# A change to a kernel

A Trainium2 kernel in raw Bass. Each change is traced through the code before it is run; then its result is given, and at the end why.

## The inputs

From the reference program:

~~~python
kernel_name = 'mk_seq_postln_d2_jaxref_r8_9dad73'
~~~

The reference program's inputs, by name, type and shape:

~~~text
L0_attn_query: float32 [2, 1024, 128]
L0_attn_Wq: float32 [16, 128, 64]
L0_attn_Wk: float32 [16, 128, 64]
L0_attn_Wv: float32 [16, 128, 64]
L0_attn_Wp: float32 [1024, 128]
L0_attn_bp: float32 [128]
L0_ffn_ln_gamma: float32 [128]
L0_ffn_ln_beta: float32 [128]
L0_ffn_fc1_q: int32 [128, 512]
L0_ffn_fc1_scales: float32 [1, 512]
L0_ffn_fc1_bias: float32 [512]
L0_ffn_fc2_q: int32 [512, 128]
L0_ffn_fc2_scales: float32 [4, 128]
L0_ffn_fc2_bias: float32 [128]
L1_attn_wq: float32 [128, 128]
L1_attn_wk: float32 [128, 128]
L1_attn_wv: float32 [128, 128]
L1_attn_wo: float32 [128, 128]
L1_ffn_norm_weight: float32 [128]
L1_ffn_router_w: float32 [8, 128]
L1_ffn_sw1: float32 [128, 512]
L1_ffn_sb1: float32 [512]
L1_ffn_sw2: float32 [512, 128]
L1_ffn_sb2: float32 [128]
L1_ffn_ew1: float32 [8, 128, 512]
L1_ffn_eb1: float32 [8, 512]
L1_ffn_ew2: float32 [8, 512, 128]
L1_ffn_eb2: float32 [8, 128]
~~~

## The kernel

This version passes the check below. Parts that the changes do not touch are left out, as marked.

~~~python
from contextlib import ExitStack
import concourse.bass as bass
from concourse import mybir
ALU = mybir.AluOpType
ACT = mybir.ActivationFunctionType
AX = mybir.AxisListType
F32 = mybir.dt.float32
F32R = mybir.dt.float32r
F16 = mybir.dt.float16
BF16 = mybir.dt.bfloat16
I32 = mybir.dt.int32
U32 = mybir.dt.uint32
P = 128
CH = 512
# ... lines 15 to 19 left out
def attend_heads(nc, a, persist):
    X, xhi, xlo, V, ident = (persist[k] for k in ("X", "xhi", "xlo", "V", "ident"))
    E = P // 2
    T, H, VW = X.shape[1], V.shape[1], V.shape[3]
    PAIRS = H // 2
    TB = T // persist["B"]
    N = TB * P
    PAIRS_ALL = PAIRS * persist["B"]
    UNITS = N // P
    SCALE = float(E) ** -0.5
    DEN = E
# ... lines 31 to 34 left out
    HB = CH // E
    V_N = T * H // HB
# ... lines 37 to 42 left out
    by_pool = [sum(len(POOL_UNITS[j]) for j in range(s + 1)) for s in range(4)]
    by_dve = [UNITS * (s + 1) - by_pool[s] for s in range(4)]
    with ExitStack() as ctx:
        sb = lambda n, s, d: ctx.enter_context(nc.sbuf_tensor(n, s, d))
        ps = lambda n: ctx.enter_context(nc.psum_tensor(n, [P, CH], F32))
        sem = lambda n: ctx.enter_context(nc.semaphore(n))
        probs = sb("probs", [P, 2, UNITS, CH], F32)
        probs_lo = sb("probs_lo", [P, 2, UNITS, CH], F16)
        ka = [sb(f"ka{i}", [P, N], F32R) for i in range(2)]
        kb = [sb(f"kb{i}", [P, N], F32R) for i in range(2)]
        qa = [sb(f"qa{i}", [P, N], F32R) for i in range(2)]
        qb = [sb(f"qb{i}", [P, N], F32R) for i in range(2)]
        t_hi = {w: sb(f"t{w}_hi", [P, N], F32R) for w in "qk"}
        t_lo = {w: sb(f"t{w}_lo", [P, N], F32R) for w in "qk"}
        v_now = [sb(f"v_now{i}", [P, UNITS, VW], F16) for i in range(2)]
        w_raw = {w: sb(f"w{w}_raw", [P, P], F32) for w in "qk"}
        w_hi = {w: sb(f"w{w}_hi", [P, P], F32R) for w in "qk"}
        w_lo = {w: sb(f"w{w}_lo", [P, P], F32R) for w in "qk"}
        o_parts = sb("o_parts", [P, 2, 4, P + 1], F32)
        o_pair, wp_pair, fq = persist["o_pair"], persist["wp_pair"], persist["ffn"]
        o_turned = sb("o_turned", [P, CH], F32)
        rden = sb("rden", [P, 4], F32)
        maxes = sb("maxes", [P, UNITS, 2], F32)
        negmax = sb("negmax", [P, 4, 4], F32R)
        bank_s = [ps(f"bank_s{i}") for i in range(2)]
        bank_m = [ps(f"bank_m{i}") for i in range(2)]
        bank_o = [ps(f"bank_o{i}") for i in range(2)]
        bank_x = [ps(f"bank_x{i}") for i in range(2)]
        ones_ready = sem("kb_ones_ready")
        staged = sem("weights_staged")
        x_filled = [sem(f"bank_x{i}_filled") for i in range(2)]
        x_taken = [sem(f"bank_x{i}_taken") for i in range(2)]
        hi_made = sem("qk_hi_ready")
        head_in = [sem(f"head{i}_in") for i in range(2)]
        tail_in = [sem(f"tail{i}_in") for i in range(2)]
        v_in = [sem(f"v_now{i}_in") for i in range(2)]
        wp_in = sem("wp_pair_in")
        row_in = [sem(f"negmax_row{i}_in") for i in range(4)]
        m_filled, m_reduced = sem("max_scores_ready"), sem("max_reduced")
        c_ready = sem("negmax_ready")
        s_filled, exp_done = sem("scores_ready"), sem("exp_done")
        lo_dve, lo_pool = sem("probs_lo_by_vector"), sem("probs_lo_by_gpsimd")
        pv_done, rden_ready, o_taken, o_added = sem("pv_done"), sem("rden_ready"), sem("o_taken"), sem("o_added")
        raw_in = sem("weights_raw_in")
        zeros, zeros_ready = sb("zeros", [P, P], F32), sem("zeros_ready")
        wstep = sem("weights_hi_staged")
        wv_raw = probs[:, 1, 0:H * E // CH, :].rearrange("p k n -> p (k n)")
# ... lines 90 to 95 stand in the diff
        zeroed, ident_ready, v_ones_ready = sem("ident_zeroed"), sem("ident_ready"), sem("v_ones_ready")
        turned, xhi_ready, xlo_ready = sem("x_turned"), sem("xhi_ready"), sem("xlo_ready")
        wvhi_ready, wvlo_ready = sem("wvhi_ready"), sem("wvlo_ready")
        v_filled, vhi_done, vlo_done = sem("v_filled"), sem("vhi_done"), sem("vlo_done")
        block = ctx.enter_context(nc.Block())
        HEAD_DMAS, TAIL_DMAS = 16 * 4, 16 * 2
        def over_steps(eng, step, before, after, stretches=((0, PAIRS_ALL - 2),)):
            def turn(i, lo):
                step(i, 2)
                step(i, 3)
                step(i + 1, 0, lo=lo)
                step(i + 1, 1, lo=lo)
            before()
            step(0, 0, first=True)
            step(0, 1, first=True)
            for lo, hi in stretches:
                with eng.Fori(lo, hi) as i:
                    turn(i, lo)
            turn(PAIRS_ALL - 2, PAIRS_ALL - 2)
            step(PAIRS_ALL - 1, 2, last=True)
            step(PAIRS_ALL - 1, 3, last=True)
            after()
        no_next = lambda i: isinstance(i, int) and i == PAIRS_ALL - 1
        def max_at(i, s, u, first, last):
            h, c = s // 2, s % 2
            j = c * UNITS + u - MAX_LAG
            if j < 0:
                return h, 2 * i + h, j + MAX_N
            return None if last and h == 1 else (1 - h, 2 * i + h + 1, j)
        x0_base = lambda i: 5 * i - 2
        x1_base = lambda i: 3 * i + 2
        X0_END = x0_base(PAIRS_ALL) - 1
        def x0_use(i, s):
            return x0_base(i) + (2 if s and no_next(i) else 3 * s)
        def part_use(k, i):
            if k == 1:
                return 2 if isinstance(i, int) and i == 0 else x0_base(i) + 2
            return x1_base(i) + (0, None, 1, 2)[k]
        @block.sync
        def _(sp):
            value = lambda v: v if isinstance(v, int) else sp.snap(v)
            def load_head(h, i, used_up=0):
# ... lines 138 to 143 left out
                rows = slice(h * E, (h + 1) * E)
                f = lambda a: a.bitcast(F32)
                for dst, src in ((ka[h][0:E, :], t_hi["k"]), (qa[h][0:E, :], t_hi["q"]), (qa[h][E:P, :], t_hi["q"]),
                                 (ka[h][E:P, :], t_lo["k"])):
                    sp.dma_start(f(dst), f(src[rows, :])).then_inc(head_in[h], 16)
                for dst, src in ((kb[h][0:E, :], t_hi["k"]), (qb[h][0:E, :], t_lo["q"])):
                    sp.dma_start(f(dst), f(src[rows, :])).then_inc(tail_in[h], 16)
            def load_row(h, c, n):
                sp.wait_ge(c_ready, n + 1)
                dst = qb[h][E:E + 1, c * CH:(c + 1) * CH].bitcast(F32).rearrange("o (p t) -> o p t", t=4)
                sp.dma_start(dst, negmax[:, 2 * h + c, :].bitcast(F32)).then_inc(row_in[2 * h + c], 16)
            def load_weights(i):
                first_head = value((i % PAIRS) * 2)
                if not (isinstance(i, int) and i == 0):
                    sp.wait_ge(staged, i)
                for w in "qk":
                    src = persist["W" + w][bass.ds(first_head, 2), :, :].rearrange("h d e -> d h e")
                    sp.dma_start(w_raw[w][:].rearrange("d (h e) -> d h e", e=E), src).then_inc(raw_in, 16)
            def load_v(h, i, used_up=0):
                at = (((i % PAIRS) * 2 + h) * T + (i // PAIRS) * TB) * VW
                if not (isinstance(used_up, int) and used_up == 0):
                    sp.wait_ge(pv_done, used_up)
                src = V[:].rearrange("p h t v -> p (h t v)")[:, bass.ds(at, UNITS * VW)]
                sp.dma_start(v_now[h][:].rearrange("p t v -> p (t v)"), src).then_inc(v_in[h], 16)
            def load_wp(i, first):
                head = value((i % PAIRS) * 2)
                if not first:
                    sp.wait_ge(x_taken[0], X0_END if no_next(i) else x0_base(i) + 5)
                rows_of = persist["Wp"].rearrange("(e h) o -> h e o", h=H)
                src = rows_of[bass.ds(head, 2), :, :]
                sp.dma_start(wp_pair[0:E, :], src[0]).then_inc(wp_in, 16)
                sp.dma_start(wp_pair[E:P, :], src[1]).then_inc(wp_in, 16)
            def before():
                x = a["L0_attn_query"].rearrange("b (t p) d -> p (b t) d", p=P)
                for g in range(T // 4):
                    sp.dma_start(X[:, 4 * g:4 * g + 4, :], x[:, 4 * g:4 * g + 4, :]).then_inc(x_in[g], 16)
                    if g == 0:
                        load_weights(0)
                load_weights(1)
# ... lines 183 to 189 stand in the diff
                    load_head(1, i, 0 if first else 32 * i)
                    if not no_next(i):
                        load_weights(i + 2)
                    load_row(0, 1, 4 * i + 1)
                if s == 1:
                    load_v(1, i, 0 if first else 16 * i)
                    load_row(1, 0, 4 * i + 2)
                if s == 2:
                    if not last:
                        load_head(0, i + 1, 32 * i + 16)
                    load_row(1, 1, 4 * i + 3)
                    load_wp(i, isinstance(i, int) and i == 0)
                if s == 3 and not last:
                    load_v(0, i + 1, 16 * i + 8)
                    load_row(0, 0, 4 * i + 4)
            def after():
                row = lambda ap: ap.rearrange("(o n) -> o n", o=1)
                F = fq["b1_rows"].shape[0] * P
                for g in range(2):
                    sp.wait_ge(v_in[g], 16 * PAIRS_ALL)
                sp.dma_start(fq["q1"], a["L0_ffn_fc1_q"]).then_inc(fq["w_in"], 16)
                sp.dma_start(fq["s1"], a["L0_ffn_fc1_scales"].broadcast_to((P, F))).then_inc(fq["w_in"], 16)
                sp.dma_start(fq["q2"], a["L0_ffn_fc2_q"].rearrange("(f p) n -> p f n", p=P)).then_inc(fq["w_in"], 16)
                sp.dma_start(fq["s2"], a["L0_ffn_fc2_scales"].rearrange("(o f) n -> o f n", o=1).broadcast_to((P, F // P, P))).then_inc(fq["w_in"], 16)
                sp.dma_start(fq["b1_rows"][:], a["L0_ffn_fc1_bias"].rearrange("(f p) -> f p", p=P)).then_inc(fq["rows_in"], 16)
                sp.dma_start(fq["affine_rows"][0:1, :], row(a["L0_ffn_ln_gamma"])).then_inc(fq["rows_in"], 16)
                sp.dma_start(fq["affine_rows"][1:2, :], row(a["L0_ffn_ln_beta"])).then_inc(fq["rows_in"], 16)
                sp.dma_start(fq["b2_row"][:], row(a["L0_ffn_fc2_bias"]).broadcast_to((P, P))).then_inc(fq["rows_in"], 16)
            over_steps(sp, step, before, after)
        @block.tensor
        def _(pe):
            def project(which, c, i, bank, use, batch):
                pe.wait_ge(staged, i + 1)
                if not (isinstance(use, int) and use == 0):
                    pe.wait_ge(x_taken[bank], use)
                col = batch * N + c * CH
                out, xs = bank_x[bank][:], slice(col, col + CH)
                nc.tensor.matmul(out, w_lo[which][:], xhi[:, xs], start=True, stop=False)
# ... lines 228 to 236 left out
            def times_v(i, s, done, upto):
                v = v_now[s // 2]
                hi_of = probs[:, s % 2].bitcast(BF16).rearrange("p k (q two) -> p k q two", two=2)
                for n in range(done, upto):
# ... lines 241 to 246 left out
                        pe.wait_ge(lo_pool, by_pool[3] * i + by_pool[s])
                        pe.wait_ge(lo_dve, by_dve[3] * i + by_dve[s])
                    qs = slice(qt * P, (qt + 1) * P)
                    acc = bank_o[qt % 2]
                    low = lambda: nc.tensor.matmul(acc[:, 0:E + 1], probs_lo[:, s % 2, kt, qs], v[:, kt, 0:E + 1],
                                                   start=False, stop=False, skip_group_check=True)
                    if kt == UNITS - 1:
                        low()
                    last = nc.tensor.matmul(acc[:, 0:2 * E + 1], hi_of[:, kt, qs, 1], v[:, kt, 0:2 * E + 1],
                                            start=(kt == 0), stop=(kt == UNITS - 1))
                    if kt < UNITS - 1:
                        low()
                    else:
                        last.then_inc(pv_done, 1)
            def turn_o(i, c, use):
                pe.wait_ge(o_added, 4 * i + c + 3)
                pe.wait_ge(x_taken[0], use)
                for t in range(4):
                    last = nc.tensor.transpose(bank_x[0][:, t * P:(t + 1) * P], o_pair[:, c, t, :], ident[:])
                last.then_inc(x_filled[0], 1)
            def times_wp(i, c, use):
                pe.wait_ge(x_taken[0], use)
                pe.wait_ge(wp_in, 32 * (i + 1))
                for t in range(4):
                    last = nc.tensor.matmul(bank_x[0][:, t * P:(t + 1) * P], o_turned[:, t * P:(t + 1) * P],
                                            wp_pair[:], start=True, stop=True)
                last.then_inc(x_filled[0], 1)
            def before():
                pe.wait_ge(ident_ready, 1)
                for g in range(T // 4):
                    pe.wait_ge(x_in[g], 16)
                    for j in range(4):
                        last = nc.tensor.transpose(bank_t[g][:, j * P:(j + 1) * P], X[:, 4 * g + j, :], ident[:])
                    last.then_inc(turned, 1)
                pe.wait_ge(xlo_ready, TB // 4)
                for w, c, bank, use in (("q", 0, 1, 0), ("q", 1, 0, 0), ("k", 0, 1, 1), ("k", 1, 0, 1)):
                    project(w, c, 0, bank, use, 0)
                pe.wait_ge(xlo_ready, T // 4)
# ... lines 285 to 292 stand in the diff
                    nc.tensor.matmul(out, xhi[:, xs], wv_hi[:, ws], start=False, stop=True).then_inc(v_filled, 1)
                    j = (n - FIRST_MAX_AT) // 2
                    if n == FIRST_MAX_AT:
# ... lines 296 to 302 stand in the diff
                    n = 32 * i + 8 * s + u
                    if not (first and s == 0 and u < 2):
                        pe.wait_ge(exp_done, n - 1)
                    ks, qs = slice(u * P, (u + 1) * P), slice(c * CH, (c + 1) * CH)
                    nc.tensor.matmul(bank_s[u % 2][:], ka[h][:, ks], qa[h][:, qs], start=True, stop=False)
                    if u == 0:
                        pe.wait_ge(row_in[s], 16 * (i + 1))
                        if s == 0 and first:
                            pe.wait_ge(ones_ready, 1)
                        if c == 0:
                            pe.wait_ge(tail_in[h], TAIL_DMAS * (i + 1))
                    nc.tensor.matmul(bank_s[u % 2][:], kb[h][0:E + 1, ks], qb[h][0:E + 1, qs], start=False, stop=True).then_inc(s_filled, 1)
                    if m := max_at(i, s, u, first, last):
                        if m[2] == 0:
                            pe.wait_ge(head_in[1 - h], HEAD_DMAS * (i + 1 + h))
                        max_scores(m[0], m[2], MAX_N * m[1] + m[2])
                    if not (first and s == 0):
                        pi, psn = (i, s - 1) if s else (i - 1, 3)
                        times_v(pi, psn, PV_TO[u - 1] if u else 0, PV_TO[u])
                    if (s, u) in PROJECT_AT and not no_next(i):
                        w, ch, k = PROJECT_AT[s, u]
                        project(w, ch, i + 1, PART_BANK[k], part_use(k, i), 0 if first else (lo + 2) // PAIRS)
                    if not first and s < 2:
                        if u == OT_AT:
                            turn_o(i - 1, s, x0_use(i, s))
                        if u == Y_AT:
                            times_wp(i - 1, s, x0_use(i, s) + 1)
            def after():
                i = PAIRS_ALL
                NF = fq["b1_rows"].shape[0]
                pe.wait_ge(fq["rows_in"], 64)
                pe.wait_ge(x_taken[1], x1_base(PAIRS_ALL - 1))
                nc.tensor.transpose(bank_x[1][:, 0:NF], fq["b1_rows"][:], ident[0:NF, 0:NF])
                nc.tensor.transpose(bank_x[1][:, NF:NF + 2], fq["affine_rows"][:], ident[0:2, 0:2]).then_inc(fq["cols_turned"], 1)
                pe.wait_ge(fq["h_done"], 1)
                for j in range(4):
                    last = nc.tensor.transpose(bank_m[0][:, j * P:(j + 1) * P], fq["h"][:, 0, j, :], ident[:])
                last.then_inc(fq["turned"], 1)
                times_v(i - 1, 3, 0, 4 * UNITS)
                pe.wait_ge(wp_in, 32 * PAIRS_ALL)
            B = persist["B"]
            over_steps(pe, step, before, after, [(max(b * PAIRS - 2, 0), (b + 1) * PAIRS - 2) for b in range(B)])
        @block.scalar
        def _(act):
            def take_part(which, c, bank, filled):
                act.wait_ge(x_filled[bank], filled)
                nc.scalar.copy(t_hi[which][:, c * CH:(c + 1) * CH], bank_x[bank][:]).then_inc(hi_made, 1)
            def take_o(i, s, qt):
                act.wait_ge(rden_ready, 16 * i + 4 * s + qt + 1)
                src = bank_o[qt % 2][:]
                out = o_parts[:, s % 2, qt, :]
                nc.scalar.activation(out, src[:, 0:P + 1], ACT.Copy, scale=rden[:, qt:qt + 1]).then_inc(o_taken, 1)
            def take_turned(filled):
                act.wait_ge(x_filled[0], filled)
                nc.scalar.copy(o_turned[:], bank_x[0][:]).then_inc(x_taken[0], 1)
            def before():
                act.dma_start(wv_raw.rearrange("d (h e) -> d h e", e=E), a["L0_attn_Wv"].rearrange("h d e -> d h e")).then_inc(wv_in, 16)
                act.dma_start(bp_rows, a["L0_attn_bp"].rearrange("(o n) -> o n", o=1).broadcast_to((P, P))).then_inc(bp_in, 16)
                for g in range(T // 4):
                    act.wait_ge(turned, g + 1)
                    nc.scalar.copy(xhi[:, g * CH:(g + 1) * CH], bank_t[g][:]).then_inc(xhi_ready, 1)
                act.wait_ge(wv_in, 16)
                nc.scalar.copy(wv_hi, wv_raw).then_inc(wvhi_ready, 1)
                for w, c, bank, filled in (("q", 0, 1, 1), ("q", 1, 0, 1), ("k", 0, 1, 2), ("k", 1, 0, 2)):
                    take_part(w, c, bank, filled)
                for n in range(V_N):
                    t, hb = n // (H // HB), n % (H // HB)
# ... lines 370 to 375 stand in the diff
                    if (s, u - 1) in PROJECT_AT and not no_next(i):
                        w, ch, k = PROJECT_AT[s, u - 1]
                        if k in (0, 2):
                            loaded, dmas = (head_in, HEAD_DMAS) if k == 0 else (tail_in, TAIL_DMAS)
                            for g in (0, 1):
                                act.wait_ge(loaded[g], dmas * (i + 1))
                        take_part(w, ch, PART_BANK[k], part_use(k, i) + 1)
                    n = 32 * i + 8 * s + u
                    act.wait_ge(s_filled, n + 1)
                    nc.scalar.activation(probs[:, c, u, :], bank_s[u % 2][:], ACT.Exp, scale=SCALE).then_inc(exp_done, 1)
                    if u == 0 and not (first and s < 2):
                        bi, bs = (i, s - 2) if s >= 2 else (i - 1, s + 2)
                        for qt in GROUPS_AT[UNITS - 1]:
                            take_o(bi, bs, qt)
                    if u and u - 1 in GROUPS_AT and not (first and s == 0):
                        bi, bs = (i, s - 1) if s else (i - 1, 3)
                        if not first:
                            act.wait_ge(o_added, 4 * i + (1 if s == 2 else s - 2))
                        for qt in GROUPS_AT[u - 1]:
                            take_o(bi, bs, qt)
                    if not first and s < 2 and u == OT_AT + 1:
                        take_turned(x0_use(i, s) + 1)
                if last and s == 2:
                    act.wait_ge(fq["eps_set"], 3)
                    for b0 in range(2):
                        root_of_input(nc, act, fq, b0)
            def after():
                i = PAIRS_ALL
                NF = fq["b1_rows"].shape[0]
                act.wait_ge(fq["cols_turned"], 1)
                nc.scalar.copy(fq["b1"][:], bank_x[1][:, 0:NF])
                nc.scalar.copy(fq["affine"][:], bank_x[1][:, NF:NF + 2]).then_inc(fq["cols_ready"], 1)
                for qt in GROUPS_AT[UNITS - 1]:
                    take_o(i - 1, 2, qt)
                act.wait_ge(fq["turned"], 1)
                act.wait_ge(fq["cols_ready"], 1)
                nc.scalar.activation(fq["h_turned"][:, 0, :], bank_m[0][:], ACT.Identity, bias=fq["affine"][:, 1:2],
                                     scale=fq["affine"][:, 0:1]).then_inc(fq["turned_taken"], 1)
                act.wait_ge(o_added, 4 * i - 2)
                for qt in range(4):
                    take_o(i - 1, 3, qt)
            over_steps(act, step, before, after)
        @block.vector
        def _(dve):
            def reduce(j, n):
                dve.wait_ge(m_filled, n + 1)
                nc.vector.tensor_reduce(maxes[:, j // 2, j % 2:j % 2 + 1], bank_m[j % 2][:], AX.X, ALU.max).then_inc(m_reduced, 1)
            def negate(h, c, j0, n, rows):
                dve.wait_ge(m_reduced, j0)
                if not (isinstance(rows, int) and rows < 4):
                    dve.wait_ge(row_in[2 * h + c], n)
                nc.vector.tensor_reduce(negmax[:, 2 * h + c, :], maxes[:, 4 * c:4 * c + 4, :], AX.X, ALU.max,
                                        negate=True).then_inc(c_ready, 1)
            def invert(i, s, qt):
                dve.wait_ge(pv_done, 16 * i + 4 * s + qt + 1)
                nc.vector.reciprocal(rden[:, qt:qt + 1], bank_o[qt % 2][:, DEN:DEN + 1]).then_inc(rden_ready, 1)
            def add_y(i, c, filled):
                dve.wait_ge(x_filled[0], filled)
                x_flat = X[:].rearrange("p t d -> p (t d)")
                at = ((i // PAIRS) * TB + 4 * c) * P
                xs = x_flat[:, bass.ds(at, CH)]
                nc.vector.tensor_tensor(xs, xs, bank_x[0][:], ALU.add).then_inc(x_taken[0], 1)
            def make_lo(which, c, bank, n, i=None):
                if i is not None:
                    for g in (0, 1):
                        dve.wait_ge(tail_in[g], TAIL_DMAS * (i + 1))
                dve.wait_ge(hi_made, n + 1)
                cs = slice(c * CH, (c + 1) * CH)
                nc.vector.tensor_tensor(t_lo[which][:, cs], bank_x[bank][:], t_hi[which][:, cs].bitcast(F32),
                                        ALU.subtract).then_inc(x_taken[bank], 1)
            def before():
                for h in range(2):
                    last = nc.vector.memset(kb[h][E:E + 1, :].bitcast(F32), 1.0)
                last.then_inc(ones_ready, 1)
                for g in range(T // 4):
                    dve.wait_ge(xhi_ready, g + 1)
                    nc.vector.tensor_tensor(xlo[:, g * CH:(g + 1) * CH], bank_t[g][:],
# ... lines 453 to 466 stand in the diff
                        if j == MAX_N // 2:
                            negate(0, 0, MAX_N // 2, 0, 0)
            def step(i, s, first=False, last=False, lo=0):
                h, c = s // 2, s % 2
                for u in range(UNITS):
                    if m := max_at(i, s, u, first, last):
                        reduce(m[2], MAX_N * m[1] + m[2])
                    if not first and s < 2 and u == Y_AT + 1:
                        add_y(i - 1, s, x0_use(i, s) + 2)
                    if (s, u - 1) in PROJECT_AT and not no_next(i):
                        w, ch, k = PROJECT_AT[s, u - 1]
                        make_lo(w, ch, PART_BANK[k], 4 * (i + 1) + k, i if k == 0 else None)
                    if u == MAX_LAG:
                        if c == 0:
                            negate(h, 1, MAX_N * (2 * i + h) + MAX_N, 16 * i, 0 if first or (isinstance(i, int) and i == 0) else 4)
                        if c == 1 and not (last and h == 1):
                            negate(1 - h, 0, MAX_N * (2 * i + h + 1) + MAX_N // 2, 16 * (i + h), 0 if first and h == 0 else 4)
                    if u not in POOL_UNITS[s]:
                        n = 32 * i + 8 * s + u
                        dve.wait_ge(exp_done, n + 1)
                        p = probs[:, c, u, :]
                        hi = p.bitcast(BF16).rearrange("p (q two) -> p q two", two=2)[:, :, 1]
                        nc.vector.tensor_tensor(probs_lo[:, c, u, :], p, hi, ALU.subtract).then_inc(lo_dve, 1)
                    if u in GROUPS_AT and not (first and s == 0):
                        bi, bs = (i, s - 1) if s else (i - 1, 3)
                        for qt in GROUPS_AT[u]:
                            invert(bi, bs, qt)
                    if last:
                        ffn_ahead(s, u)
            def ffn_ahead(s, u):
                EPS = 1e-5
                if (s, u) == (2, 5):
                    for n, v in enumerate((EPS, EPS * EPS, EPS / 4)):
                        nc.vector.memset(fq["eps"][:, n:n + 1], v).then_inc(fq["eps_set"], 1)
                    sums_of_input(nc, dve, X, fq, 0)
                if (s, u) == (2, 6):
                    sums_of_input(nc, dve, X, fq, 1)
                if (s, u) == (3, 1):
                    for g in range(2):
                        dve.wait_ge(v_in[g], 16 * PAIRS_ALL)
                if s == 3 and u in (1, 2):
                    normalise_ffn(nc, dve, X, fq, u - 1)
                if (s, u) == (3, 4):
                    dve.wait_ge(fq["w_in"], 64)
                    for w in "12":
                        nc.vector.scalar_tensor_tensor(out=fq["w" + w], in0=fq["q" + w], scalar=-128.0, in1=fq["s" + w],
                                                       op0=ALU.add, op1=ALU.mult).then_inc(fq[f"w{w}_ready"], 1)
            def after():
                i = PAIRS_ALL
                for qt in range(4):
                    invert(i - 1, 3, qt)
            over_steps(dve, step, before, after)
        @block.gpsimd
        def _(pool):
            def stage(i):
                pool.wait_ge(raw_in, 32 * i + 32)
                for w in "qk":
                    last = nc.gpsimd.tensor_tensor(w_hi[w][:], w_raw[w][:], zeros[:], ALU.add)
                last.then_inc(wstep, 1)
                pool.wait_ge(wstep, i + 1)
                for w in "qk":
                    last = nc.gpsimd.tensor_tensor(w_lo[w][:], w_raw[w][:], w_hi[w][:].bitcast(F32), ALU.subtract)
                last.then_inc(staged, 1)
            def add_o(i, s):
                pool.wait_ge(o_taken, 16 * i + 4 * s + 4)
                h, c = s // 2, s % 2
                nc.gpsimd.tensor_tensor(o_pair[:, c, :, h * E:(h + 1) * E], o_parts[:, c, :, 0:E], o_parts[:, c, :, E + 1:P + 1],
                                        ALU.add).then_inc(o_added, 1)
            def before():
                make_identity(nc, pool, ident, zeroed, ident_ready)
# ... lines 537 to 547 stand in the diff
            def step(i, s, first=False, last=False, lo=0):
                c = s % 2
                for u in range(UNITS):
                    if u in POOL_UNITS[s]:
                        n = 32 * i + 8 * s + u
                        pool.wait_ge(exp_done, n + 1)
                        p = probs[:, c, u, :]
                        hi = p.bitcast(BF16).rearrange("p (q two) -> p q two", two=2)[:, :, 1]
                        nc.gpsimd.tensor_tensor(probs_lo[:, c, u, :], p, hi, ALU.subtract).then_inc(lo_pool, 1)
                    if u == 1 and not (first and s < 2):
                        bi, bs = (i, s - 2) if s >= 2 else (i - 1, s + 2)
                        add_o(bi, bs)
                    if s == 1 and u == UNITS - 1 and not no_next(i):
                        pool.wait_ge(x_filled[1], x1_base(i) + 3)
                        stage(i + 2)
            def after():
                i = PAIRS_ALL
                add_o(i - 1, 2)
                add_o(i - 1, 3)
            over_steps(pool, step, before, after)
def quantised_ffn(nc, a, persist):
    X, ident, fq = persist["X"], persist["ident"], persist["ffn"]
    T = X.shape[1]
    CHUNKS = T // 4
    F = a["L0_ffn_fc1_q"].shape[1]
    NF = F // P
    LATE = CHUNKS // 2
    with ExitStack() as ctx:
        sb = lambda n, s, d=F32: ctx.enter_context(nc.sbuf_tensor(n, s, d))
        ps = lambda n: ctx.enter_context(nc.psum_tensor(n, [P, CH], F32))
        sem = lambda n: ctx.enter_context(nc.semaphore(n))
        w1, w2, b1, b2_row, affine = (fq[n] for n in ("w1", "w2", "b1", "b2_row", "affine"))
        h, h_turned, eps, mv, rstd = (fq[n] for n in ("h", "h_turned", "eps", "mv", "rstd"))
        o_pair, wp_pair = persist["o_pair"], persist["wp_pair"]
        o_turned = fq["o_turned"]
        quarter_b2 = sb("quarter_b2", [P, P])
        y = sb("y", [P, 2, NF, CH])
        out_stats, out_mv = sb("ln_out_stats", [P, 4, 6]), sb("ln_out_mean_var", [P, 4, 2])
# ... lines 586 to 604 left out
        def _(sp):
            for n, w in enumerate(("wq", "wk", "wv", "wo")):
# ... lines 607 to 679 left out
        def _(act):
            def take_o(c):
                act.wait_ge(o_filled, c + 1)
                nc.scalar.copy(o_turned[:, c, :], bank_z[c][:]).then_inc(o_copied, 1)
# ... lines 684 to 700 left out
            for c in range(CHUNKS):
# ... lines 702 to 706 left out
                elif c + 1 < CHUNKS:
# ... lines 708 to 713 left out
        def _(dve):
# ... lines 715 to 719 left out
            def enter(c):
                dve.wait_ge(h_done, c + 1)
                for j in range(4):
                    t = 4 * c + j
                    last = nc.vector.tensor_scalar(X[:, t, :], X[:, t, :], mv[:, c, j, 0:1], rstd[:, c, 0, j:j + 1],
                                                   ALU.subtract, ALU.mult)
# ... lines 726 to 746 left out
            def finish(c):
# ... lines 748 to 750 left out
                for j in range(4):
                    t = 4 * c + j
                    last = nc.vector.tensor_scalar(X[:, t, :], X[:, t, :], out_mv[:, j, 0:1], out_rstd[:, j:j + 1],
                                                   ALU.subtract, ALU.mult)
# ... lines 755 to 783 left out
def normalise_ffn(nc, dve, X, fq, c):
# ... lines 785 to 789 left out
    for j in range(4):
        last = nc.vector.tensor_scalar(fq["h"][:, c % 2, j, :], X[:, 4 * c + j, :], fq["mv"][:, c, j, 0:1],
                                       fq["rstd"][:, c, 1, j:j + 1], ALU.subtract, ALU.mult)
    last.then_inc(fq["h_done"], 1)
def attend_once(nc, a, persist):
    X, ident, B = persist["X"], persist["ident"], persist["B"]
    T = X.shape[1]
    TB = T // B
    N = TB * P
    S = B * N
    HALVES = N // CH
    INV_SCALE = float(P / 16) ** -0.5
    VW = 2 * P + 2
    STEPS = B * HALVES
    with ExitStack() as ctx:
        sb = lambda n, s, d=F32: ctx.enter_context(nc.sbuf_tensor(n, s, d))
        ps = lambda n: ctx.enter_context(nc.psum_tensor(n, [P, CH], F32))
        sem = lambda n: ctx.enter_context(nc.semaphore(n))
# ... lines 808 to 811 left out
        V = sb("v1_parts", [P, T, VW], F16)
        ones, row = sb("ones_square", [P, P], F32R), sb("negmax_row", [P, S], F32R)
        maxes, negmax = sb("maxes1", [P, T, HALVES]), sb("negmax1", [P, T], F32R)
        probs = sb("probs1", [P, 2, TB, CH])
# ... lines 816 to 836 left out
        exp_done, pv_done = sem("exp1_done"), sem("pv1_done")
# ... lines 838 to 847 left out
        def make_lo(unit, eng, step, kt, made):
            eng.wait_ge(exp_done, TB * step + kt + 1)
            p = probs[:, step % 2, kt, :]
            if step >= 2:
                eng.wait_ge(pv_done, 4 * (step - 1))
            unit.tensor_tensor(probs_lo[:, step % 2, kt, :], p, p.bitcast(BF16).rearrange("p (q two) -> p q two", two=2)[:, :, 1],
                               ALU.subtract).then_inc(made, 1)
        @block.gpsimd
        def _(pool):
            nc.gpsimd.memset(row[:].bitcast(F32), 0.0).then_inc(ones_ready, 1)
            for w in range(2):
                pool.wait_ge(shared_hi, w + 1)
                nc.gpsimd.tensor_tensor(persist["shared_lo"][w][:], persist["shared_raw"][w][:],
                                        persist["shared_hi"][w][:].bitcast(F32), ALU.subtract).then_inc(shared_lo, 1)
# ... lines 862 to 874 left out
        def _(pe):
            def bank(n):
# ... lines 877 to 879 left out
                elif m >= Q0:
                    pe.wait_ge(parts_taken, m - Q0 + 1)
                elif m >= X0:
# ... lines 883 to 915 left out
            def scores(step, kt):
# ... lines 917 to 920 left out
                elif step or kt >= 4:
# ... lines 922 to 933 left out
            def times_v(step, qt):
# ... lines 935 to 941 left out
                hi_of = probs[:, step % 2].bitcast(BF16).rearrange("p k (q two) -> p k q two", two=2)
                acc, qs = bank_o[n % 2], slice(qt * P, (qt + 1) * P)
                for kt in range(TB):
                    low = lambda: nc.tensor.matmul(acc[:, 0:P + 1], probs_lo[:, step % 2, kt, qs], V[:, b * TB + kt, 0:P + 1],
# ... lines 946 to 948 left out
                    last = nc.tensor.matmul(acc[:, 0:2 * P + 1], hi_of[:, kt, qs, 1], V[:, b * TB + kt, 0:2 * P + 1],
# ... lines 950 to 982 left out
        def _(act):
            act.wait_ge(w_turned, 2)
            nc.scalar.copy(w_t[:].rearrange("p n e -> p (n e)"), bank_m[0][:]).then_inc(w_ready, 1)
            nc.scalar.copy(small[:], bank_m[1][:, 0:SMALL]).then_inc(w_ready, 1)
            for c in range(CK):
                act.wait_ge(a_filled, X0 + c + 1)
                nc.scalar.copy(xt[:, c * CH:(c + 1) * CH], bank_a[(X0 + c) % 4][:]).then_inc(xt_ready, 1)
            for n in range(2 * CK):
                w, c = "qk"[n // CK], n % CK
                act.wait_ge(a_filled, Q0 + n + 1)
                nc.scalar.copy(hi[w][:, c * CH:(c + 1) * CH], bank_a[(Q0 + n) % 4][:]).then_inc(parted, 1)
            for c in range(CK):
                act.wait_ge(a_filled, V0 + c + 1)
                nc.scalar.copy(V[:, 4 * c:4 * c + 4, 0:P], bank_a[(V0 + c) % 4][:].rearrange("p (t d) -> p t d", d=P)).then_inc(parted, 1)
            for w in range(2):
                nc.scalar.copy(persist["shared_hi"][w][:], persist["shared_raw"][w][:]).then_inc(shared_hi, 1)
            for step in range(STEPS + 1):
                for kt in range(TB):
                    if step < STEPS:
                        n = TB * step + kt
                        act.wait_ge(a_filled, S0 + n + 1)
                        nc.scalar.activation(probs[:, step % 2, kt, :], bank_a[(S0 + n) % 4][:], ACT.Exp,
# ... lines 1005 to 1010 left out
                    if step == STEPS and kt == TB - 3:
# ... lines 1012 to 1014 left out
                        nc.scalar.copy(nt_hi[:, 0:CH], nt[:, 0:CH]).then_inc(ln["nt_hi_ready"], 1)
# ... lines 1016 to 1020 left out
        def _(dve):
# ... lines 1022 to 1024 left out
            nc.vector.memset(V[:, :, P:P + 1], 1.0).then_inc(ones_ready, 1)
            dve.wait_ge(ones_ready, 3)
            for n in range(2 * CK):
# ... lines 1028 to 1030 left out
                nc.vector.tensor_tensor(lo[w][:, cs], bank_a[(Q0 + n) % 4][:], hi[w][:, cs].bitcast(F32),
                                        ALU.subtract).then_inc(parts_taken, 1)
            for c in range(CK):
                dve.wait_ge(parted, 2 * CK + c + 1)
                nc.vector.tensor_tensor(V[:, 4 * c:4 * c + 4, P + 1:2 * P + 1], bank_a[(V0 + c) % 4][:].rearrange("p (t d) -> p t d", d=P),
                                        V[:, 4 * c:4 * c + 4, 0:P], ALU.subtract).then_inc(parts_taken, 1)
# ... lines 1037 to 1068 left out
            nc.vector.tensor_tensor(nt_lo[:, 0:CH], nt[:, 0:CH], nt_hi[:, 0:CH].bitcast(F32), ALU.subtract).then_inc(ln["nt_lo_ready"], 1)
def mix_experts(nc, a, persist, out):
    X, ident, n_tok, small = persist["X"], persist["ident"], persist["n_tok"], persist["moe_small"]
    T = X.shape[1]
    CK = T // 4
    S = T * P
    NE, _, F = a["L1_ffn_ew1"].shape
# ... lines 1076 to 1078 left out
    with ExitStack() as ctx:
        sb = lambda n, s, d=F32: ctx.enter_context(nc.sbuf_tensor(n, s, d))
        ps = lambda n: ctx.enter_context(nc.psum_tensor(n, [P, CH], F32))
        sem = lambda n: ctx.enter_context(nc.semaphore(n))
# ... lines 1083 to 1182 left out
        def _(pool):
            nc.gpsimd.iota(lane_i[:], [[1, NE]], base=0, channel_multiplier=0).then_inc(lane_ready, 1)
            nc.gpsimd.memset(y_sum[:], 0.0).then_inc(lane_ready, 1)
            def ffn(n, half, m=None):
                first_ffn = isinstance(n, int) and n == 0
                for c in range(CK):
                    for f in range(NF if first_ffn else LO_POOL):
# ... lines 1190 to 1193 left out
                        nc.gpsimd.tensor_tensor(h_lo[:, f, :], r[:, f, :], h_hi[:, f, :].bitcast(F32), ALU.subtract).then_inc(lo_pool, 1)
# ... lines 1195 to 1199 left out
        def _(pe):
# ... lines 1201 to 1232 left out
            def second_product(n, half, c, f):
# ... lines 1234 to 1240 left out
                elif f == 0:
# ... lines 1242 to 1267 left out
            def ffn(n, half, m=None):
                first_ffn, last_ffn = (isinstance(n, int) and n == v for v in (0, NE))
                for c in range(CK):
                    for f in range(NF):
# ... lines 1272 to 1274 left out
                        elif not first_ffn:
# ... lines 1276 to 1297 left out
        def _(act):
            def biases(n, half):
                nc.scalar.copy(b2_now[:, half, :], small[:, bass.ds(n + B2_AT, 1)])
                nc.scalar.copy(b1_now[:, half, :], small[:, bass.ds(NF * n, NF)]).then_inc(b1_ready, 1)
            def split_weights(n, half):
# ... lines 1303 to 1306 left out
                for w in range(2):
                    nc.scalar.copy(w_hi[half][w][:], w_raw[w][:]).then_inc(w_hi_ready, 1)
                biases(n, half)
            def take_hi(c):
                cs = slice(c * CH, (c + 1) * CH)
                act.wait_ge(nt_ready, c + 1)
                nc.scalar.copy(nt_hi[:, cs], nt[:, cs]).then_inc(hi_ready, 1)
# ... lines 1314 to 1318 left out
            def rectify(n, half, c, f):
                k = TILES * n + NF * c + f
                act.wait_ge(h_filled, k + 1)
                if not (isinstance(n, int) and n == 0 and c == 0):
# ... lines 1323 to 1325 left out
                    elif first_ffn or f < LO_POOL:
# ... lines 1327 to 1330 left out
            def lead(n, c, f):
# ... lines 1332 to 1335 left out
                nc.scalar.copy(h_hi[:, f, :], r[:, f, :]).then_inc(hi_act, 1)
            def ffn(n, half, m=None):
                first_ffn, last_ffn = (isinstance(n, int) and n == v for v in (0, NE))
                act.wait_ge(b1_ready, n + 1)
                for c in range(CK):
                    for f in range(NF):
# ... lines 1342 to 1348 left out
                        elif f - 1 in (0, 2):
# ... lines 1350 to 1355 left out
                    if first_ffn and c == GATES_AT:
                        for g in range(CK):
                            act.wait_ge(comb_turned, g + 1)
                            nc.scalar.copy(comb_t[:, g * CH:(g + 1) * CH], bank_c[g % 2][0:NE, :]).then_inc(comb_t_ready, 1)
# ... lines 1360 to 1376 left out
        def _(dve):
            nc.vector.memset(eps[:], 1e-5).then_inc(eps_set, 1)
            def take_lo(c):
                cs = slice(c * CH, (c + 1) * CH)
                dve.wait_ge(hi_ready, c + 1)
                nc.vector.tensor_tensor(nt_lo[:, cs], nt[:, cs], nt_hi[:, cs].bitcast(F32), ALU.subtract).then_inc(lo_ready, 1)
# ... lines 1383 to 1392 left out
            def split_weights(n, half):
                dve.wait_ge(w_hi_ready, 2 * n)
                for w in range(2):
                    last = nc.vector.tensor_tensor(w_lo[half][w][:], w_raw[w][:], w_hi[half][w][:].bitcast(F32), ALU.subtract)
# ... lines 1397 to 1402 left out
            def rest(n, c):
                dve.wait_ge(hi_dve, hi_dve_count(n, c, NF - 1))
                nc.vector.tensor_tensor(h_lo[:, NF - 1, :], r[:, NF - 1, :], h_hi[:, NF - 1, :].bitcast(F32),
                                        ALU.subtract).then_inc(lo_dve, 1)
# ... lines 1407 to 1434 left out
            def normalise(c):
                for j in range(4):
                    last = nc.vector.tensor_scalar(y[:, 4 * c + j, :], bank_out[c][:, j * P:(j + 1) * P], mv[:, c, j, 0:1],
                                                   rstd[:, c, j:j + 1], ALU.subtract, ALU.mult)
# ... lines 1439 to 1503 left out
def build(nc, a, out):
    B, S, D = a["L0_attn_query"].shape
    H, _, E = a["L0_attn_Wq"].shape
    T = B * S // P
    with ExitStack() as ctx:
# ... lines 1509 to 1517 left out
        H, E_V = a["L0_attn_Wq"].shape[0], 2 * a["L0_attn_Wq"].shape[2] + 2
        arena = sb("arena", [P, H * T * E_V // 2], F32)
# ... lines 1520 to 1532 left out
        ffn.update(q1=q1.bitcast(I32), s1=s1, q2=by_rows(q2.bitcast(I32)), s2=by_rows(s2))
# ... lines 1534 to 1540 left out
        with ExitStack() as layer0:
            sb0 = lambda n, s, d: layer0.enter_context(nc.sbuf_tensor(n, s, d))
            persist.update(xhi=sb0("xhi", [P, B * S], F32R), xlo=sb0("xlo", [P, B * S], F32R),
                           V=arena[:].bitcast(F16).rearrange("p (h t v) -> p h t v", h=H, t=T))
# ... lines 1545 to 1548 left out
        for which in ("hi", "lo"):
# ... lines 1550 to 1554 left out
        for which in ("nt_hi", "nt_lo"):
# ... lines 1556 to 1582 left out
def normalise_tokens(nc, dve, X, n_tok, ln, c):
# ... lines 1584 to 1586 left out
    for j in range(4):
        t = 4 * c + j
        last = nc.vector.tensor_scalar(n_tok[:, t, :], X[:, t, :], ln["mv"][:, c, j, 0:1], ln["rstd"][:, c, 1, j:j + 1],
                                       ALU.subtract, ALU.mult)
    last.then_inc(ln["n_ready"], 1)
def normalise_input(nc, pool, X, ln, c):
# ... lines 1593 to 1597 left out
    nc.gpsimd.tensor_tensor(x, x, wide(ln["mv"][:, c, :, 0]), ALU.subtract).then_inc(ln["done"], 1)
# ... lines 1599 to 1645 left out
~~~

## The check

Each version is built for the chip and then run in the instruction-level simulator with its race detector on. The run must end, and the outputs must be finite and agree with the reference within bounds. A version can fail by a data race, a semaphore race, a deadlock, NaN or inf, wrong values, a read of memory that it has not written, or a refusal by the build. The simulator fills memory that was never written with NaN and refuses most reads of bytes that still belong to an earlier tile. The race detector takes semaphore waits and drains, with what follows from them, as order. Queue order serves between TensorE's matmuls and transposes, except in the row-tile case below; on another engine it does not order a compute instruction's write after an earlier compute instruction's read, whatever the distance. It also counts as data races, when nothing orders them, two engines on one PSUM bank and 32-partition quadrant, reads included; two matmuls from different row tiles of one tiling mode into one bank and quadrant; and two Pool instructions in which different Q7 cores both read or both write the same 16 partitions, the cores being counted from each operand's start partition. A wait on an engine's compute instruction covers its earlier compute instructions. Most reads of SBUF or PSUM bytes last written under another tensor's name are refused, padding included.

## Change 1, to the kernel above

~~~diff
--- before.py
+++ after.py
@@ -90,6 +90,10 @@
         wv_hi, wv_lo = ka[1][:, 0:H * E], qa[1][:, 0:H * E]
         bp_rows = o_turned[:, 0:P]
         bank_t = [bank_m[0], bank_m[1], bank_s[0], bank_s[1]]
+        V_BY_POOL = [n for n in range(V_N) if n % 4 == 3]
+        v_copy = probs[:, 0, 4:6, :]
+        v_copied, vlo_pool = sem("v_copied"), sem("vlo_by_gpsimd")
+        by_pool_upto = lambda n: sum(m <= n for m in V_BY_POOL)
         bank_v = [bank_o[0], bank_o[1], bank_s[0], bank_s[1]]
         x_in = [sem(f"x{g}_in") for g in range(T // 4)]
         wv_in, bp_in = sem("wv_in"), sem("bp_in")
@@ -183,7 +187,8 @@
                 load_head(0, 0)
                 load_row(0, 0, 0)
                 sp.wait_ge(v_ones_ready, 2)
-                sp.wait_ge(vlo_done, V_N)
+                sp.wait_ge(vlo_done, V_N - len(V_BY_POOL))
+                sp.wait_ge(vlo_pool, len(V_BY_POOL))
                 load_v(0, 0)
             def step(i, s, first=False, last=False, lo=0):
                 if s == 0:
@@ -285,8 +290,10 @@
                 pe.wait_ge(wvlo_ready, 1)
                 for n in range(V_N):
                     t, hb = n // (H // HB), n % (H // HB)
-                    if n >= 4:
-                        pe.wait_ge(vlo_done, n - 3)
+                    if n - 4 in V_BY_POOL:
+                        pe.wait_ge(v_copied, by_pool_upto(n - 4))
+                    elif n >= 4:
+                        pe.wait_ge(vlo_done, n - 3 - by_pool_upto(n - 4))
                     out, ws, xs = bank_v[n % 4][:], slice(hb * CH, (hb + 1) * CH), slice(t * P, (t + 1) * P)
                     nc.tensor.matmul(out, xlo[:, xs], wv_hi[:, ws], start=True, stop=False)
                     nc.tensor.matmul(out, xhi[:, xs], wv_lo[:, ws], start=False, stop=False)
@@ -296,7 +303,8 @@
                         pe.wait_ge(head_in[0], HEAD_DMAS)
                     if (n - FIRST_MAX_AT) % 2 == 0 and 0 <= j < FIRST_MAX:
                         max_scores(0, j, j)
-                pe.wait_ge(vlo_done, V_N)
+                pe.wait_ge(vlo_done, V_N - len(V_BY_POOL))
+                pe.wait_ge(v_copied, len(V_BY_POOL))
             def step(i, s, first=False, last=False, lo=0):
                 h, c = s // 2, s % 2
                 for u in range(UNITS):
@@ -370,6 +378,12 @@
                     act.wait_ge(v_filled, n + 1)
                     nc.scalar.copy(V[:, hb * HB:(hb + 1) * HB, t, 0:E],
                                    bank_v[n % 4][:].rearrange("p (h e) -> p h e", e=E)).then_inc(vhi_done, 1)
+                    if n in V_BY_POOL:
+                        k = by_pool_upto(n) - 1
+                        if k >= 2:
+                            act.wait_ge(vlo_pool, k - 1)
+                        nc.scalar.copy(v_copy[:, k % 2, :], bank_v[n % 4][:]).then_inc(v_copied, 1)
+                act.wait_ge(vlo_pool, len(V_BY_POOL))
             def step(i, s, first=False, last=False, lo=0):
                 c = s % 2
                 for u in range(UNITS):
@@ -453,14 +467,13 @@
                                             xhi[:, g * CH:(g + 1) * CH].bitcast(F32), ALU.subtract).then_inc(xlo_ready, 1)
                 for n, (w, c, bank) in enumerate((("q", 0, 1), ("q", 1, 0), ("k", 0, 1), ("k", 1, 0))):
                     make_lo(w, c, bank, n)
-                dve.wait_ge(wvhi_ready, 1)
-                nc.vector.tensor_tensor(wv_lo, wv_raw, wv_hi.bitcast(F32), ALU.subtract).then_inc(wvlo_ready, 1)
                 for n in range(V_N):
                     t, hb = n // (H // HB), n % (H // HB)
-                    dve.wait_ge(vhi_done, n + 1)
-                    nc.vector.tensor_tensor(V[:, hb * HB:(hb + 1) * HB, t, E + 1:2 * E + 1],
-                                            bank_v[n % 4][:].rearrange("p (h e) -> p h e", e=E),
-                                            V[:, hb * HB:(hb + 1) * HB, t, 0:E], ALU.subtract).then_inc(vlo_done, 1)
+                    if n not in V_BY_POOL:
+                        dve.wait_ge(vhi_done, n + 1)
+                        nc.vector.tensor_tensor(V[:, hb * HB:(hb + 1) * HB, t, E + 1:2 * E + 1],
+                                                bank_v[n % 4][:].rearrange("p (h e) -> p h e", e=E),
+                                                V[:, hb * HB:(hb + 1) * HB, t, 0:E], ALU.subtract).then_inc(vlo_done, 1)
                     j = (n - FIRST_MAX_AT) // 2
                     if (n - FIRST_MAX_AT) % 2 == 0 and 0 <= j < FIRST_MAX:
                         reduce(j, j)
@@ -537,11 +550,19 @@
                 nc.gpsimd.memset(zeros[:], 0.0).then_inc(zeros_ready, 1)
                 pool.wait_ge(zeros_ready, 1)
                 stage(0)
+                pool.wait_ge(wvhi_ready, 1)
+                nc.gpsimd.tensor_tensor(wv_lo, wv_raw, wv_hi.bitcast(F32), ALU.subtract).then_inc(wvlo_ready, 1)
                 pool.wait_ge(x_filled[0], 2)
                 pool.wait_ge(x_filled[1], 2)
                 stage(1)
                 nc.gpsimd.memset(V[:, :, :, 2 * E + 1:2 * E + 2], 0.0).then_inc(v_ones_ready, 1)
                 nc.gpsimd.memset(V[:, :, :, E:E + 1], 1.0).then_inc(v_ones_ready, 1)
+                for k, n in enumerate(V_BY_POOL):
+                    t, hb = n // (H // HB), n % (H // HB)
+                    pool.wait_ge(v_copied, k + 1)
+                    pool.wait_ge(vhi_done, n + 1)
+                    nc.gpsimd.tensor_tensor(V[:, hb * HB:(hb + 1) * HB, t, E + 1:2 * E + 1], v_copy[:, k % 2].rearrange("p (h e) -> p h e", e=E),
+                                            V[:, hb * HB:(hb + 1) * HB, t, 0:E], ALU.subtract).then_inc(vlo_pool, 1)
                 pool.wait_ge(bp_in, 16)
                 pool.wait_ge(turned, T // 4)
                 nc.gpsimd.tensor_tensor(X[:], X[:], bp_rows.unsqueeze(1).broadcast_to((P, T, P)), ALU.add)
~~~

### Trace

1. Hunks in order.
 - H1 adds V_BY_POOL (n % 4 == 3), v_copy = `probs[:, 0, 4:6, :]`, semaphores v_copied and vlo_pool, and the counter by_pool_upto.
 - H2 (sync): the wait on vlo_done V_N becomes two waits before `load_v(0, 0)`.
 - H3 (PE): the bank_v reuse wait is split between v_copied and vlo_done.
 - H4 (PE): the two final waits.
 - H5 (ACT): a second copy of bank_v[3] into v_copy, with a wait on vlo_pool, then a closing wait.
 - H6 (DVE): the wv_lo subtract is removed and the units in V_BY_POOL are skipped.
 - H7 (Pool): wv_lo subtract after stage(0), and the V low parts after the V memsets.

2. Sizes. HB = 512/64 = 8. wv_hi fits ka[1], so H*E <= N. Taking T=16 and H=16 as a trial, V_N = 32 and V_BY_POOL = 3, 7, ..., 31, eight units; 24 remain for DVE. Other T and H only change the trip count. No tensor is allocated, and `by_pool_upto` does not shadow the list `by_pool`.

3. Operands on Pool. v_copy and V are in SBUF, so the PSUM ban on GpSimd is respected: bank_v is read by ACT, not by Pool. `v_copy[:, k % 2]` is [P, 512], rearranged to [P, 8, 64], matching V's slice. Inputs are F32 and F16 with F16 out, the mix the DVE subtract used. The wv_lo subtract has F32 inputs and F32R out, the form of `stage`'s w_lo. All start at partition 0, so each Q7 core stays on its own 16 partitions, and no new Pool instruction reads another core's output.

4. PE bank reuse. n=4: 0 is not in the list, wait vlo_done >= 1-0 = 1, DVE unit 0. n=6: vlo_done >= 3, unit 2. n=7: 3 is in the list, v_copied >= 1. n=8: vlo_done >= 5 - by_pool_upto(4) = 4; DVE units 0, 1, 2, 4 give 4. n=19: v_copied >= 4 for unit 15. n=31: v_copied >= 7 for unit 27. n=30: vlo_done >= 27 - 6 = 21; units up to 26 less six (3..23) are 21. Exact. A DVE unit waits on vhi_done, so ACT's read is covered as well. v_copied follows both ACT reads of its bank, since a wait on a compute instruction covers the engine's earlier compute instructions.

5. Could ACT and DVE collide on bank_s[1]? All pool units use bank 3, so DVE never reads it in this loop. The earlier DVE reader, the bank_t[3] subtraction, is ordered by PE's `pe.wait_ge(xlo_ready, T // 4)`. For the others DVE waits `vhi_done, n + 1` while ACT works on another bank.

6. v_copy slots. k=0 and 1 write slots 0 and 1 freely. k=2 waits vlo_pool >= 1, Pool's reading of k=0. k=7 waits 6, the reading of k=5. Pool waits v_copied k+1 before reading. The slot is safe in both directions.

7. Does v_copy share bytes with something live? wv_raw is `probs[:, 1, ...]`, the other half. The Exp into `probs[:, 0, 4, :]` in step 0 comes after `act.wait_ge(vlo_pool, len(V_BY_POOL))`. ACT's v_copy write and the later Exp write both run on ACT with that Pool wait between them, and Pool waited for each copy.

8. wv_lo moved. Its inputs: wv_raw from the DMA, which ACT waited on, and wv_hi from ACT, both behind `pool.wait_ge(wvhi_ready, 1)`. PE waits wvlo_ready before using wv_lo. Can ACT overwrite wv_raw (Exp at s=1, u=0) while Pool reads? Pool's wvlo_ready, PE's wait, v_filled, ACT's wait: ordered. The bytes of ka[1] and qa[1] are rewritten by `load_head(1, 0)` from the sync queue. Some of its waits are in omitted lines, but sync has already waited vlo_done 24 and vlo_pool 8. The latter passes through v_copied and v_filled for n=31, so all PE reads of wv_hi and wv_lo, and Pool's own, precede it.

9. Waits that left with the removed DVE block: wvhi_ready on DVE. DVE's next reads of V wait vhi_done. PE's wvlo_ready no longer covers DVE's make_lo. Which PE writes needed that? V units go to bank_o and bank_s, not bank_x. Max products go to bank_m, whose transposed-X readers are under xlo_ready. Later bank_x use has its own x_taken waits in `project`. The max_scores waits are partly omitted, and no printed line shows them leaning on the removed order.

10. End of the phase. PE waits vlo_done 24 (covers units 28, 29, 30, hence bank_o and bank_s[0]) and v_copied 8 (unit 31, bank_s[1]). The first scores, u < 2, take no exp_done wait, so these two close it. Sync's `load_v(0, 0)` has both low counters and v_ones_ready; the high parts are covered through vhi_done. Every later load_v is on the same queue behind those waits.

11. Is there a cycle? Pool: ident, stage(0), then wvhi_ready, which needs ACT's X copies, PE's turns and the Wv DMA only; PE's turns need ident_ready, issued earlier. PE's q and k projections need staged >= 1, already given. stage(1) needs x_filled 2 on both banks, reached when ACT and DVE drain the first two; raw_in 64 comes after staged 1. Next are two memsets and the loop. ACT at k=2 waits vlo_pool 1, which needs v_copied 1 and vhi_done 4, both past. PE at n=15 waits v_copied 3, which needs Pool's first unit. No edge runs back, since Pool waits for nothing from PE steps inside its loop.

12. Pool's X + bp_rows now runs later. Does DVE's add_y or ACT's write of o_turned overtake it? Both follow turn_o, which waits o_added from Pool, and that increment covers Pool's earlier instructions. PE's X transposes come first by `turned`. The memsets hit columns E and 2E+1 of V, disjoint from 0:E and E+1:2E+1.

13. Values. ACT copies F32 PSUM to F32, so v_copy minus the F16 high part equals the old difference. wv_lo is the same subtraction on another engine. Each n is written once, by DVE or Pool.

14. Weighing: no fault found. The riskiest new access is ACT's scratch in probs[:, 0, 4:6], read by Pool and later overwritten by Exp; `act.wait_ge(vlo_pool, len(V_BY_POOL))` closes it. Remaining doubt lies in omitted waits of load_head and max_scores. The forecast is a pass.

Verdict before the run: it passes the check (chance of passing: 90 in 100).

### Result

The version passed the check. It also gave the right result on a Trainium2 chip.

## Why change 1 passed

A near version failed with a data race:

~~~text
RaceCondition: Single-core race (core 0)
WRITE(probs) without proper synchronization with prior op READ(probs) which is Pool instruction #26, but this WRITE is only synchronized with Pool instructions through #25.
Prior Instruction I-4185 :  PL TensorTensor wait:S[vhi_done]>=28 out=[dt.float16@arena_set+18395:[[33280, 128], [2080, 8], [1, 64]]] in=[dt.float32@probs_set+2048:[[8192, 128], [1, 512]], dt.float16@arena_set+18330:[[33280, 128], [2080, 8], [1, 64]]] op=AluOpType.subtract  update:S[vlo_by_gpsimd]++1
[cut]
~~~

From that version to this one:

~~~diff
--- before.py
+++ after.py
@@ -384,4 +384,5 @@
                             act.wait_ge(vlo_pool, k - 1)
                         nc.scalar.copy(v_copy[:, k % 2, :], bank_v[n % 4][:]).then_inc(v_copied, 1)
+                act.wait_ge(vlo_pool, len(V_BY_POOL))
             def step(i, s, first=False, last=False, lo=0):
                 c = s % 2
~~~

The weakest place is the scratch `v_copy = probs[:, 0, 4:6, :]`. ScalarE fills it, Pool reads it, and step 0 later writes the same bytes with the Exp into `probs[:, c, u, :]`. The closing `act.wait_ge(vlo_pool, len(V_BY_POOL))` orders Pool's last reads before that write.

The near version lacks only this line. Its message names a Pool read at `probs_set+2048`, and 2048 = 4·512 is slot 0 of `v_copy`. The wait `S[vhi_done]>=28` makes it n = 27, k = 6. The last ScalarE wait in the loop comes at k = 7, `act.wait_ge(vlo_pool, k - 1)`, value 6, which covers k = 0 to 5. That fits "only synchronized with Pool instructions through #25". The read for k = 6 (#26) stays uncovered, and so does the one for k = 7.

The cut message does not name the writer. It is likely the Exp at s = 0, u = 4. With the line, ScalarE waits for 8, so both last reads precede every Exp.

The deciding rule comes from the task's check and the message: a write on one engine after a read on another needs a semaphore wait that covers that read. The Trainium skill's overview agrees that engines synchronise only through semaphores.

The trace in hindsight. The forecast was right. Step 7 decided it, with step 6 giving the slot count: the last loop wait reaches only k = 5, and the closing wait covers k = 6 and 7. No step's conclusion is false, but the reason at the end of step 11 is loose: through `v_copied` Pool does wait on PE's `v_filled`, and there is no cycle because each wait back on Pool names only earlier units. The message's shapes confirm the trial sizes of step 2: 33280/2080 = 16 heads, 2080/130 = 16 token tiles, so V_N = 32 with eight Pool units. The counts in step 4 hold: v_copied 7 at n = 31, vlo_done 21 at n = 30. Steps 8, 9 and 14 left doubts on omitted lines of `load_head` and `max_scores`. The simulator pass settles them for the checker, and the chip run gave the right result.

To carry over. When idle bytes of a buffer serve as a two-slot scratch between engines, check that the buffer's next writer waits for the last two reads, since the in-loop reuse wait stops two units short.
